# Delta-rule attention layer with short convolutions between low-rank expert feed-forwards

A Trainium2 kernel in raw Bass, and a series of changes to it. Each change is traced through the code, then its result is given.

The attention part runs 32 items (`NCK`: four head groups times eight chunks of 64 tokens) through a software pipeline in which every compute engine executes its own `slot(t)`. Inside a slot the names `im5`, `im4`, `nm1`, `n0`, `n1` and `n2` are the items `t + 5` down to `t - 2`, so each engine works on several items at different stages. TensorE forms the products in eight PSUM banks that serve several purposes in turn (bank 2 is both `F_BANK` and `DG_BANK`), ScalarE evaluates activations and copies PSUM out, Vector does convolutions, decays and sums, GpSimd forms block totals and the convolution history, and the sync queue moves weights and rows. Semaphores counted per item order the engines; `after(sem, count)` skips a count that is not positive and caps it at 32. A layer norm and an expert feed-forward run ahead of the pipeline.

## The inputs

The reference program's inputs, by name, type and shape:

~~~text
L0_attn_hidden_states: float32 [2, 512, 256]
L0_attn_Wq: float32 [256, 2048]
L0_attn_Wk: float32 [256, 2048]
L0_attn_Wv: float32 [256, 2048]
L0_attn_conv_q: float32 [4, 1, 2048]
L0_attn_conv_k: float32 [4, 1, 2048]
L0_attn_conv_v: float32 [4, 1, 2048]
L0_attn_Wb: float32 [256, 16]
L0_attn_Wfa: float32 [256, 128]
L0_attn_Wfb: float32 [128, 2048]
L0_attn_Wga: float32 [256, 128]
L0_attn_Wgb: float32 [128, 2048]
L0_attn_A_log: float32 [1, 1, 16, 1]
L0_attn_dt_bias: float32 [2048]
L0_attn_rms_scale: float32 [128]
L0_attn_Wo: float32 [2048, 256]
L0_ffn_W_base: float32 [256, 256]
L0_ffn_b_base: float32 [256]
L0_ffn_A_s: float32 [256, 16]
L0_ffn_B_s: float32 [16, 256]
L0_ffn_A_r: float32 [6, 256, 16]
L0_ffn_B_r: float32 [6, 16, 256]
L0_ffn_W_router: float32 [256, 6]
L0_ffn_b_router: float32 [6]
~~~

## The kernel

This version passes the check below. Parts that the changes do not touch are left out, as marked.

~~~python
from contextlib import ExitStack
import numpy as np
import concourse.bass as bass
from concourse import mybir
ALU = mybir.AluOpType
ACT = mybir.ActivationFunctionType
F32 = mybir.dt.float32
U8 = mybir.dt.uint8
AX = mybir.AxisListType
ds = bass.ds
P = 128
B, S, HID = 2, 512, 256
H, D = 16, 128
TAPS = 4
E, R, TOP = 6, 16, 2
T = B * S
C = 64
QUARTER = P // 4
NCH = S // C
KT = HID // P
G = 4
NG = H // G
UN = G * P
HU = UN // 2
LEVELS = [1 << l for l in range(C.bit_length() - 1)]
NL = len(LEVELS)
LN_EXP = "natural_log_exp_and_others"
SILU_TANH = "silu_and_others"
SOFTPLUS = "softplus"
EPS_L2, EPS_RMS, EPS_LN = 1e-6, 1e-5, 1e-5
SCALE = float(D) ** -0.5
RW = (1 + E) * R
NROW = RW + 1
DT = 3 * TAPS
ITEMS = G * B
HALF = NCH // 2
UC = G * C
HC = UC // 2
TT0, NMAT0, AQ0 = 0, 1, NL + 1
L_BANK = (7, 3, 0, 0, 6, 1)
Y_BANK = (None, 3, 4, 1, 5, 4)
TM_BANK = (None, 0, 3, 4, 5)
TT_BANK = (None, 7, 0, 6, 4, 2)
T0_BANK, DG_BANK, KT_BANK, VR_BANK, U_BANK, O_BANK, OT_BANK, WO_BANK = 0, 2, 6, 7, 3, 0, 4, 6
Q_BANK, K_BANK, NN_BANK, V_BANK, F_BANK, GT_BANK = 1, 5, 6, 7, 2, 4
FRONT_BANKS = (0, 3, 4)
TURN_BANKS = ((0, 2), (1, 3)), ((0, 2), FRONT_BANKS[0:2]), ((1, 2), (0, 4))
LOW_BANKS = (4, 5), (3, 5)
HW_BANKS = (6, 7), (7, 6)
S_BANK = 6
NCK = NG * NCH
PW = S // 2
def build(nc, a, out):
    ctx = ExitStack()
    with ctx:
        def sb(name, shape):
            return ctx.enter_context(nc.sbuf_tensor(name, shape, F32))
        def sems(names):
            return [ctx.enter_context(nc.semaphore(x)) for x in names.split()]
        psum = ctx.enter_context(nc.psum_tensor("psum", [P, 8, 512], F32))
        bank = [psum[:, i] for i in range(8)]
        ident = sb("ident", [P, P])
        id64 = sb("id64", [P, UC])
        ones = sb("ones", [P, P])
        masks = ctx.enter_context(nc.sbuf_tensor("masks", [P, NL, HU], U8))
        eps = sb("eps", [P, 2])
        eps_ln = sb("eps_ln", [P, HALF])
        rs, us, osq, og, oT, kst, vs, sp = (sb(x, [P, UN])[:, :] for x in "rs us osq og oT kst vs sp".split())
        sdec = sb("sdec", [P, B, UN])
        tmat = sb("tmat", [P, UC])[:, :]
        rows1, rows2 = rs[:, 0:P], rs[:, P:2 * P]
        sq = sb("sq", [P, 2, UN])
        rr = sb("rr", [P, 2, UN])
        rl = sb("rl", [P, UN])[:, :]
        pad = sb("pad", [P, 3, B, TAPS - 1 + PW])
        hist = sb("hist", [P, G, 3, B, TAPS - 1])
        chan = sb("chan", [P, DT + 1, H])
        rmsc = sb("rmsc", [P, 1])
        negA = sb("negA", [P, H])
        w_a = sb("w_a", [P, KT, RW + E])
        w_b = sb("w_b", [NROW, HID])
        w_base = sb("w_base", [P, KT, HID])
        brow = sb("brow", [P, E])
        below = sb("below", [P, E * E])
        x = sb("x", [P, NCH, HID])
        gate = sb("gate", [P, 2, G * D])
        hT = sb("hT", [P, KT, T])
        st = sb("st", [P, 5, NCH])
        lg = sb("lg", [P, NCH, E])
# ... lines 90 to 120 left out
        beta_rows = nc.dram_tensor("beta_rows", (NG * NCH, UN), F32, kind="Internal").ap()
# ... lines 122 to 134 left out
        in_small, in_ffn, in_low, stored = sems("in_small in_ffn in_low stored")
        ident_ready, pool_chain, dve_chain, act_chain = sems("ident_ready pool_chain dve_chain act_chain")
        rows_done, chan_ready = sems("rows_done chan_ready")
        ln_centred, ln_rstd, ln_ready, ln_tr, hT_act, hT_dve = sems("ln_centred ln_rstd ln_ready ln_tr hT_act hT_dve")
        f_low, f_sub, f_exp, f_hw, f_hwT, f_hwTs, f_out, x_ready = sems("f_low f_sub f_exp f_hw f_hwT f_hwTs f_out x_ready")
        low_done, low_copied, beta_done, beta_exp, beta_ready, beta_turned, beta_copied = sems("low_done low_copied beta_done beta_exp beta_ready beta_turned beta_copied")
        pool_free, early_squared = sems("pool_free early_squared")
        wos_ready, rms_chain = sems("wos_ready rms_chain")
        in_beta = sems("in_beta_even in_beta_odd")
        in_gate = sems("in_gate_even in_gate_odd")
        in_wo = sems("in_wo_even in_wo_odd")
        in_w = sems("in_w0 in_w1 in_w2 in_w3")
        beta_stored, = sems("beta_stored")
        conv0_done, conv1_done, conv2_done, conv3_done, dec_ready, decayed1 = sems(
            "conv0_done conv1_done conv2_done conv3_done dec_ready decayed1")
        decayed2, decayed3, decayed5, diag_done, diag_ready, f_done = sems(
            "decayed2 decayed3 decayed5 diag_done diag_ready f_done")
        gate_done, history_in, history_out, k_done, k_norm_ready, k_normed = sems(
            "gate_done history_in history_out k_done k_norm_ready k_normed")
        k_squared, kb_ready, kept0, kept1, kept2, kept4 = sems(
            "k_squared kb_ready kept0 kept1 kept2 kept4")
        kept5, kq_ready, kraw_ready, kst_done, kst_ready, level0_done = sems(
            "kept5 kq_ready kraw_ready kst_done kst_ready level0_done")
        level1_done, level2_done, level3_done, level4_done, level5_done, natural1_done = sems(
            "level1_done level2_done level3_done level4_done level5_done natural1_done")
# ... lines 160 to 167 left out
        sp_ready, state_ready, summed2, summed3, summed4, summed5 = sems(
            "sp_ready state_ready summed2 summed3 summed4 summed5")
        t0_done, t0_ready, totals1_ready, totals2_ready, turned1_done, turned1_ready = sems(
            "t0_done t0_ready totals1_ready totals2_ready turned1_done turned1_ready")
        turned2_done, turned2_ready, turned3_done, turned3_ready, turned4_done, turned4_ready = sems(
            "turned2_done turned2_ready turned3_done turned3_ready turned4_done turned4_ready")
        turned5_done, turned5_ready, turned_cleared, u_done, us_ready, v_conv2_done = sems(
            "turned5_done turned5_ready turned_cleared u_done us_ready v_conv2_done")
        v_conv3_done, v_copied, v_done, v_tapped, vs_ready, wo_done = sems(
            "v_conv3_done v_copied v_done v_tapped vs_ready wo_done")
        x_added, y1_done, y2_done, y3_done, y4_done, y5_done = sems(
            "x_added y1_done y2_done y3_done y4_done y5_done")
        block = ctx.enter_context(nc.Block())
        def tiles_of(i):
            return slice(i * HALF, (i + 1) * HALF)
        def normed(f, k):
            if f == 2 and k == 0:
                return early_hn
            return hn[:, tiles_of(k)]
        def by_batch(ap):
            return [ap[b].rearrange("(c i) d -> i c d", i=C) for b in range(B)]
        def chunk(buf, c):
            return buf[:, :, :, ds(c * C, C)]
        def gbi(ap):
            return ap.rearrange("p (g b i) -> p g b i", g=G, b=B)
        def gbi2(ap):
            return ap.rearrange("p a (m i) -> p a m i", i=C)
        def half_low(ap, h):
            return ap[:, :, h * PW:(h + 1) * PW]
        def two(ap):
            return ap.rearrange("p (b s) -> p b s", b=B)
        def head_of(i):
            return i // (2 * G) * G + i % G
        def half_of(ap, i):
            h = i // G % 2
            return ap[:, :, h * PW:(h + 1) * PW]
        def piece(t, i):
            return half_of(qkv[:, t, i % G], i)
        def tap_weight(t, tap, i):
            return chan[:, t * TAPS + tap, head_of(i):head_of(i) + 1]
        def totals(l):
            return (tots[l].rearrange("p (n t) -> p n t", t=2)[:, :, i] for i in range(2))
        def first_pairs(ap):
            pairs_of = ap.rearrange("p g b (n t) -> p (g b) n t", t=2)
            return (pairs_of[:, :, :, i] for i in range(2))
        def spread_pair(ap):
            return ap.rearrange("p (a g) b i -> p a (g b) i", a=1).broadcast_to((P, 2, G * B, C))
        def gd(ap):
            return ap.rearrange("p (g d) -> p g d", g=G)
        def half(ap, h, upper):
            if len(ap.shape) == 3:
                return ap.rearrange("p a (n t) -> p a n t", t=2 * h)[:, :, :, upper * h:upper * h + h]
            return ap.rearrange("p (n t) -> p n t", t=2 * h)[:, :, upper * h:upper * h + h]
        def blocks(ap, h):
            return ap.rearrange("p (n t) -> p n t", t=h)
        def unit(ap, u):
            return ap[:, u * P:(u + 1) * P]
        def rows(b):
            return slice(b * C, (b + 1) * C)
        def cell(ap, b, u):
            return ap[b * C:(b + 1) * C, u * C:(u + 1) * C]
        def quarter(b, j):
            return slice(b * C + j * QUARTER, b * C + (j + 1) * QUARTER)
        def block_of(ap, b, u, j):
            return ap[quarter(b, j), u * C + j * QUARTER:u * C + (j + 1) * QUARTER]
        def tokens(b, u):
            return slice(u * P + b * C, u * P + (b + 1) * C)
        def pair(first, second):
            return pairs[:, first:second + 1:second - first]
        def spread(ap, n):
            return ap.rearrange("p (m o) -> p m o", o=1).broadcast_to((ap.shape[0], ap.shape[1], n))
        N_FFN = 8 + KT - 1
        N_SMALL = 6
        N_LOW = 3
        @block.sync
        def _(eng):
# ... lines 244 to 258 left out
            TH = TAPS * H
# ... lines 260 to 275 left out
            def gate_weights(g):
                eng.dma_start(ggb[:, g % 2], a["Wgb"][:, ds(g * G * D, G * D)]).then_inc(in_gate[g % 2], 16)
            def output_weights(g):
                eng.dma_start(gwo[:, g % 2],
                              a["Wo"].rearrange("(h p) n -> p h n", p=P)[:, ds(g * G, G), :]).then_inc(in_wo[g % 2], 16)
# ... lines 281 to 286 left out
            for g in range(NG):
                eng.dma_start(beta_rows[g * NCH:(g + 1) * NCH, :].rearrange("c (u m) -> u c m", u=G),
                              beta16[g * G:(g + 1) * G, :].rearrange("u (c m) -> u c m", c=NCH)).then_inc(beta_stored, 16)
            eng.wait_ge(beta_stored, 16 * NG)
            for n in range(NCK):
                g, c = n // NCH, n % NCH
                if n >= 2:
                    eng.wait_ge(kb_ready, n - 1)
                eng.dma_start(bb[:, n % 2], beta_rows[n:n + 1, :].broadcast_to((P, UN))).then_inc(in_beta[n % 2], 16)
                if c < G and g + 1 < NG:
                    eng.wait_ge(f_done, n + G + 1)
                    head_weights(g + 1, c)
                if c == G and 1 <= g < NG - 1:
# ... lines 300 to 309 left out
        def move_hT(f, kt, i):
            src = bank[TURN_BANKS[f][i][kt]]
            if f == 1:
                return (hT[:, kt].rearrange("p (b c i) -> p c b i", b=B, c=NCH)[:, tiles_of(i)],
                        src[:, :].rearrange("p (c b i) -> p c b i", b=B, c=HALF))
            return hT[:, kt, i * 512:(i + 1) * 512], src[:, :]
        def base_of(j, c):
            return bank[TURN_BANKS[2 * j][c // HALF][c % HALF // 2]][:, (c % 2) * HID:(c % 2 + 1) * HID]
        @block.gpsimd
        def _(eng):
            eng.memset(ones[:, :], 1.0)
            for i, v in enumerate((EPS_L2, EPS_LN)):
                eng.memset(eps[:, i:i + 1], v)
            eng.memset(mhalf[:, :], -0.5)
            eng.memset(eps_ln[:, :], EPS_LN)
            eng.memset(eps_sum[:, :], EPS_RMS * D / (SCALE * SCALE))
            eng.memset(ident[:, :], 0.0).then_inc(pool_chain, 1)
            eng.wait_ge(pool_chain, 1)
            eng.affine_select(out=ident[:, :], in_=ident[:, :], compare_op=ALU.not_equal, fill=1.0,
                              base=0, pattern=[[-1, P]], channel_multiplier=1).then_inc(ident_ready, 1)
            eng.memset(fmasks, 1.0)
            eng.memset(pairs[:, :, :], 0.0).then_inc(pool_chain, 1)
            eng.wait_ge(pool_chain, 2)
            for b in range(B):
                eng.tensor_copy(
                    id64[rows(b), :].rearrange("p (u i) -> p u i", u=G),
                    ident[rows(b), rows(b)].rearrange("p (o i) -> p o i", o=1).broadcast_to((C, G, C))).then_inc(pool_chain, 1)
                eng.wait_ge(pool_chain, 3 + b)
            def level_mask(l, base, step, mult):
                h = LEVELS[l]
                v = fmasks[:, l, :].rearrange("p (n t) -> p n t", t=h)
                return eng.affine_select(out=v, in_=v, compare_op=ALU.is_ge, fill=0.0, base=base,
                                         pattern=[[step, P // (2 * h)], [0, h]], channel_multiplier=mult)
# ... lines 343 to 367 left out
            def after(sem, count):
                if count > 0:
                    eng.wait_ge(sem, min(count, NCK))
            def block_totals(p, l, first=None):
                if l:
                    lower, upper = totals(l)
                    return eng.tensor_tensor(tots[l + 1], lower, upper, ALU.mult)
                lower, upper = first_pairs(first)
                return eng.tensor_tensor(tots[1].rearrange("p (m n) -> p m n", m=G * B), lower, upper, ALU.mult)
            def clear_turned(p):
                for b in range(B):
                    last = eng.memset(tt[quarter(b, 1), p, :].rearrange("p (u i) -> p u i", i=C)[:, :, 0:QUARTER], 0.0)
                return last
            def history_in_of(i):
                if i // G % 2:
                    return eng.tensor_copy(pad[:, :, :, 0:TAPS - 1], hist[:, i % G])
                return eng.memset(pad[:, :, :, 0:TAPS - 1], 0.0)
            def slot(t):
# ... lines 386 to 404 left out
                if 0 <= n2 < NCK:
                    after(turned_cleared, n2 + 1)
                    after(osq_ready, n2 + 1)
                    eng.tensor_tensor(ssq[:, 1], ssq[:, 0], eps_sum[:, :], ALU.add).then_inc(rms_chain, 1)
                    eng.wait_ge(rms_chain, n2 + 1)
                    eng.tensor_tensor(ssq[:, 2], ssq[:, 1], mhalf[:, :], ALU.pow).then_inc(rms_ready, 1)
                if 0 <= im4 < NCK:
                    after(turned_cleared, im4 - 5)
                    if im4 <= 5:
                        after(v_conv3_done, im4)
                    history_in_of(im4).then_inc(history_in, 1)
                    after(turned_cleared, im4 - 5)
                    after(history_in, im4 + 1)
                    if im4 <= 5:
                        after(k_normed, im4 + 1)
                    if im4 <= 5:
                        after(v_copied, im4 + 1)
                    eng.tensor_copy(hist[:, im4 % G], pad[:, :, :, PW:]).then_inc(history_out, 1)
                if 0 <= nm1 < NCK:
                    after(turned_cleared, nm1 - 2)
                    after(decayed1, nm1)
                    after(dec_ready, nm1 + 4)
                    block_totals(q, 0, chunk(dec, nm1 % NCH)).then_inc(totals1_ready, 1)
            def early_inverse():
                eng.wait_ge(turned_cleared, NCK - 2)
                eng.wait_ge(early_squared, 1)
                eng.tensor_tensor(st[:, 3, tiles_of(0)], st[:, 2, tiles_of(0)], eps_ln[:, :], ALU.add).then_inc(pool_chain, 1)
                eng.wait_ge(pool_chain, 10)
                eng.tensor_tensor(st[:, 4, tiles_of(0)], st[:, 3, tiles_of(0)], mhalf[:, 0:HALF], ALU.pow).then_inc(ln_rstd, 1)
            for t in range(-5, NCK):
                slot(t)
            early_inverse()
            eng.wait_ge(ln_rstd, 5)
# ... lines 438 to 440 left out
        def _(eng):
            chain = [0]
            def link(ins):
                chain[0] += 1
                ins.then_inc(act_chain, 1)
                eng.wait_ge(act_chain, chain[0])
            def ln_scales(f, k):
# ... lines 448 to 452 left out
                link(eng.activation(st[:, 3, i], st[:, 2, i], ACT.Ln, bias=eps[:, 1:2], scale=1.0 / HID))
                eng.activation(st[:, 4, i], st[:, 3, i], ACT.Exp, scale=-0.5).then_inc(ln_rstd, 1)
            def ln_move(f, i):
                eng.wait_ge(ln_tr, 4 * f + 2 * i + 1)
                eng.activation(*move_hT(f, 0, i), ACT.Copy).then_inc(hT_act, 1)
            def ffn_exponent(j, i):
                eng.wait_ge(f_sub, 2 * j + i + 1)
                eng.activation(gt[:, tiles_of(i), :], lg[:, tiles_of(i), :], ACT.Exp).then_inc(f_exp, 1)
            def ffn_move(j, i):
                eng.wait_ge(f_hwT, 2 * j + i + 1)
                eng.activation(hwT[:, tiles_of(i), :].rearrange("p c t -> p (c t)"),
                               bank[HW_BANKS[j][i]][0:NROW, :], ACT.Copy).then_inc(f_hwTs, 1)
            eng.preload_act_table_set(LN_EXP)
            eng.wait_ge(ident_ready, 1)
# ... lines 467 to 480 left out
            def decay_low(h):
                eng.wait_ge(low_done, 1 + 2 * h)
                eng.activation(half_low(two(faT[:, :]), h), two(bank[FRONT_BANKS[2]]), ACT.Copy).then_inc(low_copied, 1)
            def gate_low(h):
                eng.wait_ge(low_done, 2 + 2 * h)
                eng.activation(gaT[:, tiles_of(h), :, :], bank[FRONT_BANKS[h]][:, :].rearrange("p (b c i) -> p c b i", b=B, i=C),
                               ACT.Copy).then_inc(low_copied, 1)
            def beta_exponent():
                eng.wait_ge(beta_done, 1)
                eng.activation(btok[:, :, :].rearrange("p c h -> p (c h)"), bank[FRONT_BANKS[2]][:, 0:NCH * H], ACT.Exp,
                               scale=-1.0).then_inc(beta_exp, 1)
            def beta_copies():
                for i in range(2):
                    eng.wait_ge(beta_turned, i + 1)
                    eng.activation(beta16[:, i * HALF * P:(i + 1) * HALF * P], bank[FRONT_BANKS[i]][0:H, :], ACT.Copy,
                                   scale=-1.0).then_inc(beta_copied, 1)
            def after(sem, count):
                if count > 0:
                    eng.wait_ge(sem, min(count, NCK))
            loaded = [LN_EXP]
            def table(name):
                if loaded[0] != name:
                    eng.preload_act_table_set(name)
                    loaded[0] = name
            def copy_natural(l):
                h = LEVELS[l]
                return eng.activation(half(tmat, h, 0), blocks(bank[TM_BANK[l]][:, 0:HC], h), ACT.Copy)
            def copy_turned(p, l):
                h = LEVELS[l]
                return eng.activation(half(tt[:, p], h, 1), blocks(bank[TT_BANK[l]][:, 0:HC], h), ACT.Copy)
            def inverse_norm(t):
                for h in range(2):
                    last = eng.activation(rr[rows(h), t], rl[rows(t)], ACT.Exp, scale=-0.5)
                return last
            def decay_state(p, n):
                for b in range(B):
                    for u in range(G if (n + 1) % NCH else 1):
                        last = eng.activation(unit(sdec[:, b], u), unit(state[:, b], u), ACT.Copy,
                                              scale=gamma[:, p, u * B + b:u * B + b + 1])
                return last
            def square_output():
                for u in range(G):
                    last = eng.activation(unit(osq, u), unit(bank[O_BANK], u), ACT.Square, accum_out=ssq[:, 0, u:u + 1])
                return last
            def scale_output():
                for u in range(G):
                    last = eng.activation(unit(og, u), unit(og, u), ACT.Copy, scale=ssq[:, 2, u:u + 1])
                return last
            def slot(t):
# ... lines 530 to 538 left out
                if 0 <= im4 < NCK:
                    after(vs_ready, im4 - 4)
                    eng.activation(piece(2, im4), two(bank[V_BANK]), ACT.Copy, scale=tap_weight(2, TAPS - 1, im4)).then_inc(v_tapped, 1)
                if 0 <= n1 < NCK:
                    after(natural3_done, n1 + 1)
                    copy_natural(3).then_inc(natural3_ready, 1)
                if 0 <= n2 < NCK:
                    if n2 >= 31:
                        after(o_done, n2 + 1)
                    square_output().then_inc(osq_ready, 1)
                    if n2 == NCK - 1:
                        ln_move(2, 0)
                    decay_state(p, n2).then_inc(sdec_ready, 1)
                if 0 <= n1 < NCK:
                    after(turned3_done, n1 + 1)
                    copy_turned(q, 3).then_inc(turned3_ready, 1)
                if 0 <= n2 < NCK:
                    after(og_ready, n2 + 1)
                    after(rms_ready, n2 + 1)
                    scale_output().then_inc(on_ready, 1)
                if 0 <= n1 < NCK:
                    after(natural4_done, n1 + 1)
                    copy_natural(4).then_inc(natural4_ready, 1)
                if 0 <= im4 < NCK:
                    if im4 == 0:
                        ln_move(1, 1)
                        decay_low(0)
                    if im4 == 1:
                        gate_low(0)
                        decay_low(1)
                    if im4 == 2:
                        gate_low(1)
                        beta_exponent()
                    if im4 == 3:
                        beta_copies()
                    if im4 == 0:
                        eng.wait_ge(chan_ready, 1)
                    table(SOFTPLUS)
                    after(f_done, im4 + 1)
                    eng.activation(sp, bank[F_BANK][:, :], ACT.Softplus,
                                   bias=chan[:, DT, head_of(im4):head_of(im4) + 1]).then_inc(sp_ready, 1)
                if 0 <= n0 < NCK:
                    if n0 <= 0:
                        after(t0_done, n0 + 1)
                    after(y5_done, n0)
                    eng.activation(tmat, bank[T0_BANK][:, 0:UC], ACT.Copy).then_inc(t0_ready, 1)
                if 0 <= n2 < NCK:
                    after(ot_done, n2 + 1)
                    eng.activation(oT, bank[OT_BANK][:, :], ACT.Copy).then_inc(ot_ready, 1)
                if 0 <= im5 < NCK:
                    if im5 <= 4:
                        after(q_done, im5 + 1)
                    eng.activation(sq[:, 0], bank[Q_BANK][:, :], ACT.Square)
                    if im5 <= 6:
                        after(k_done, im5 + 1)
                    eng.activation(sq[:, 1], bank[K_BANK][:, :], ACT.Square).then_inc(k_squared, 1)
                if 0 <= n1 < NCK:
                    after(kst_done, n1 + 1)
                    eng.activation(kst, bank[KT_BANK][:, :], ACT.Copy).then_inc(kst_ready, 1)
                    after(turned4_done, n1 + 1)
                    copy_turned(q, 4).then_inc(turned4_ready, 1)
                if 0 <= im4 < NCK:
                    table(LN_EXP)
                    after(sp_ready, im4 + 1)
                    eng.activation(half_of(dec[:, im4 % G], im4), two(sp), ACT.Exp, scale=negA[:, head_of(im4):head_of(im4) + 1]).then_inc(dec_ready, 1)
                if 0 <= n1 < NCK:
                    after(r_done, n1 + 1)
# ... lines 606 to 609 left out
                if 0 <= im5 < NCK:
                    table(LN_EXP)
                    if im5 <= 4:
                        after(norm_done, im5 + 1)
                    eng.activation(rl, bank[NN_BANK][:, :], ACT.Ln, bias=eps[:, 0:1]).then_inc(norm_ln, 1)
                if 0 <= n1 < NCK:
                    after(turned5_done, n1 + 1)
                    copy_turned(q, 5).then_inc(turned5_ready, 1)
                if 0 <= im5 < NCK:
                    table(LN_EXP)
                    after(norm_ln, im5 + 1)
                    inverse_norm(0).then_inc(q_norm_ready, 1)
                if 0 <= n0 < NCK:
                    after(turned1_done, n0 + 1)
                    copy_turned(p, 1).then_inc(turned1_ready, 1)
                if 0 <= n1 < NCK:
                    after(u_done, n1 + 1)
                    eng.activation(us, bank[U_BANK][:, :], ACT.Copy).then_inc(us_ready, 1)
                if 0 <= im5 < NCK:
                    table(LN_EXP)
                    inverse_norm(1).then_inc(k_norm_ready, 1)
                if 0 <= nm1 < NCK:
                    table(SILU_TANH)
                    after(conv3_done, nm1 + 4)
                    eng.activation(gbi(kraw[:, 0]), chunk(qkv[:, 1], nm1 % NCH), ACT.Silu).then_inc(kraw_ready, 1)
                if 0 <= n0 < NCK:
                    table(SILU_TANH)
                    after(gate_done, n0 + 1)
                    eng.wait_ge(beta_stored, 16 * NG)
                    eng.activation(gate[:, n0 % 2], bank[GT_BANK][:, :], ACT.Tanh, scale=0.5)
                    after(natural2_done, n0 + 1)
                    copy_natural(2).then_inc(natural2_ready, 1)
                    after(turned2_done, n0 + 1)
                    copy_turned(p, 2).then_inc(turned2_ready, 1)
                if 0 <= im5 < NCK:
                    after(v_conv3_done, im5)
                    if im5 <= 4:
                        after(v_done, im5 + 1)
                    eng.activation(pad[:, 2, :, TAPS - 1:], two(bank[V_BANK]), ACT.Copy).then_inc(v_copied, 1)
                if 0 <= nm1 < NCK:
                    table(SILU_TANH)
                    eng.activation(gbi(kraw[:, 1]), chunk(qkv[:, 0], nm1 % NCH), ACT.Silu).then_inc(qraw_ready, 1)
                if 0 <= n0 < NCK:
                    table(SILU_TANH)
                    eng.activation(gbi(vs), chunk(qkv[:, 2], n0 % NCH), ACT.Silu).then_inc(vs_ready, 1)
            eng.wait_ge(pool_free, 1)
            for t in range(-5, NCK - 1):
# ... lines 657 to 673 left out
        def _(eng):
            def keep_busy(count, to):
                for _ in range(count):
                    eng.matmul(bank[to][:, 0:UC], ones[:, :], id64[:, :], start=True, stop=True)
# ... lines 678 to 684 left out
            def ln_turned(f, i):
                eng.wait_ge(hT_act, 2 * f + i + 1)
                eng.wait_ge(hT_dve, 2 * f + i + 1)
# ... lines 688 to 693 left out
            def ffn_base(j, i):
                for c in range(i * HALF, (i + 1) * HALF):
                    for kt in range(KT):
                        eng.matmul(base_of(j, c), hT[:, kt, c * P:(c + 1) * P],
                                   w_base[:, kt, :], start=(kt == 0 and c % 2 == 0), stop=False, skip_group_check=True)
# ... lines 699 to 732 left out
            def low_rank(w, h, to):
                for kt in range(KT):
                    last = eng.matmul(two(bank[FRONT_BANKS[to]]), w[:, kt, :], half_low(two(hT[:, kt]), h),
                                      start=(kt == 0), stop=(kt == KT - 1))
                last.then_inc(low_done, 1)
# ... lines 738 to 751 left out
            def after(sem, count):
                if count > 0:
                    eng.wait_ge(sem, min(count, NCK))
# ... lines 755 to 760 left out
            def decay_columns(i):
                hh, h = i % G, i // G % 2
                return eng.matmul(two(bank[F_BANK]), gfb[:, hh * D:(hh + 1) * D],
                                  two(faT[:, :])[:, :, h * PW:(h + 1) * PW], start=True, stop=True)
            def gate_product(n):
                return eng.matmul(bank[GT_BANK][:, :], gaT[:, n % NCH].rearrange("p b i -> p (b i)"), ggb[:, n // NCH % 2],
                                  start=True, stop=True)
            def channel_sums():
                for t in range(2):
                    last = eng.matmul(bank[NN_BANK][rows(t), :], ones[:, 0:C], sq[:, t], start=True, stop=True)
                return last
# ... lines 772 to 821 left out
            def inverse_natural(p, l):
                h = LEVELS[l]
                o = bank[TM_BANK[l]][:, 0:HC].rearrange("p (u n t) -> p u n t", u=G, t=h)
                return block_products(o, l, tt[:, p], fmat[:, l - 1], 0)
# ... lines 826 to 835 left out
            def cells(every):
                both = [(u, b) for u in range(G) for b in range(B)]
                return both if every else both[-1:]
            def keys_state(p, n):
                for u, b in cells(n % NCH):
                    last = eng.matmul(unit(bank[VR_BANK], u)[rows(b), :], kq[:, p, 0, tokens(b, u)], unit(state[:, b], u),
                                      start=False, stop=True, skip_group_check=True)
                return last
# ... lines 844 to 861 left out
            def new_state(n):
                for u, b in cells((n + 1) % NCH):
                    last = eng.matmul(unit(bank[S_BANK + b], u), unit(kst, u)[rows(b), :], unit(us, u)[rows(b), :],
                                      start=True, stop=True)
                return last
            def turn_keys(p):
                for u in range(G):
                    last = eng.transpose(unit(bank[KT_BANK], u), unit(ks[:, p], u), ident[:, :])
                return last
# ... lines 871 to 875 left out
            def turn_output():
                for u in range(G):
                    last = eng.transpose(unit(bank[OT_BANK], u), unit(og, u), ident[:, :])
                return last
# ... lines 880 to 884 left out
            def slot(t):
# ... lines 886 to 929 left out
                if 0 <= n1 < NCK:
                    if n1 >= 31:
                        after(kept4, n1 + 1)
                    inverse_turned(q, 3).then_inc(turned3_done, 1)
                    after(natural3_ready, n1 + 1)
                    inverse_y(4).then_inc(y4_done, 1)
                if 0 <= im4 < NCK:
# ... lines 937 to 943 left out
                        low_rank(wga, 0, 0)
                        low_rank(wfa, 1, 2)
                    if im4 == 2:
                        low_rank(wga, 1, 1)
                        eng.wait_ge(low_copied, 3)
                        beta_columns()
                    if im4 == 3:
                        eng.wait_ge(low_copied, 4)
                        beta_turn()
                    if im4 == 4:
                        eng.wait_ge(low_copied, 3)
                    after(diag_ready, im4 - 3)
                    after(sp_ready, im4)
                    decay_columns(im4).then_inc(f_done, 1)
                if 0 <= im5 < NCK:
                    eng.wait_ge(in_w[im5 % G], 64 * (im5 // (2 * G)) + 64)
                    after(kept5, im5 - 5)
                    if im5 <= 4:
                        after(q_normed, im5)
                    columns(im5, 0, Q_BANK).then_inc(q_done, 1)
                if 0 <= n0 < NCK:
                    after(kept0, n0 + 1)
                    first_natural(p).then_inc(t0_done, 1)
                if 0 <= n1 < NCK:
                    after(summed4, n1 + 1)
# ... lines 969 to 1056 left out
        def _(eng):
            chain = [0]
            def link(ins):
                chain[0] += 1
                ins.then_inc(dve_chain, 1)
                eng.wait_ge(dve_chain, chain[0])
# ... lines 1063 to 1067 left out
            def ln_scale(f, k):
                i = tiles_of(k)
                eng.wait_ge(ln_rstd, 2 * f + k + 1)
                eng.tensor_tensor(normed(f, k), normed(f, k), spread(st[:, 4, i], HID), ALU.mult).then_inc(ln_ready, 1)
            def ln_move(f, i):
                eng.wait_ge(ln_tr, 4 * f + 2 * i + 2)
                eng.tensor_copy(*move_hT(f, 1, i)).then_inc(hT_dve, 1)
            def low_of(j, i):
                return bank[LOW_BANKS[j][i]][:, :].rearrange("p (c r) -> p c r", c=HALF)
            def ffn_logits(j, i):
                s = tiles_of(i)
                eng.wait_ge(f_low, 2 * j + i + 1)
                link(eng.tensor_tensor(lg[:, s, :], low_of(j, i)[:, :, RW:RW + E],
                                       brow[:, :].rearrange("p (o e) -> p o e", o=1).broadcast_to((P, HALF, E)), ALU.add))
                link(eng.tensor_reduce(sm[:, 0, s], lg[:, s, :], AX.X, ALU.max))
                eng.tensor_tensor(lg[:, s, :], lg[:, s, :], spread(sm[:, 0, s], E), ALU.subtract).then_inc(f_sub, 1)
            def ffn_gates(j, i):
# ... lines 1085 to 1101 left out
                eng.tensor_tensor(
                    hw[:, s, R:RW].rearrange("p c (e r) -> p c e r", e=E),
                    low_of(j, i)[:, :, R:RW].rearrange("p c (e r) -> p c e r", e=E),
                    gt[:, s, :].rearrange("p c (e o) -> p c e o", o=1).broadcast_to((P, HALF, E, R)), ALU.mult).then_inc(f_hw, 1)
            def ffn_add(j, k):
                for i in range(2 * k, 2 * k + 2):
# ... lines 1108 to 1113 left out
            def output_scale(g):
                eng.wait_ge(in_wo[g % 2], 16 * (g // 2) + 16)
                eng.tensor_scalar(gwo[:, g % 2], gwo[:, g % 2], rmsc[:, :], -0.5 * float(D) ** 0.5, ALU.mult, ALU.mult).then_inc(wos_ready, 1)
            eng.memset(psum[:, :, 0:UC], 0.0)
            for k in range(2):
                eng.wait_ge(in_x[k], 16 * B)
                ln_centre(0, k)
            for k in range(2):
                ln_scale(0, k)
            for k in range(2):
                ln_move(0, k)
            flat = chan[:, :, :].rearrange("p r h -> p (r h)")
            nrow2 = TAPS * H + H
            eng.wait_ge(rows_done, 1)
            eng.tensor_copy(flat[:, 0:P], bank[6][:, 0:P])
            eng.tensor_copy(flat[:, P:P + nrow2], bank[7][:, 0:nrow2])
            eng.tensor_copy(rmsc[:, :], bank[7][:, nrow2:nrow2 + 1]).then_inc(chan_ready, 1)
            eng.wait_ge(chan_ready, 1)
            eng.wait_ge(in_ffn, 16 * N_FFN)
            eng.wait_ge(pool_free, 1)
            ffn_logits(0, 0)
            ffn_gates(0, 0)
            ffn_logits(0, 1)
            ffn_gates(0, 1)
            for k in range(2):
                ffn_add(0, k)
                ln_centre(1, k)
            ln_scale(1, 0)
            ln_move(1, 0)
            ln_scale(1, 1)
            def beta_inverse():
                eng.wait_ge(beta_exp, 1)
                link(eng.tensor_scalar(btok[:, :, :], btok[:, :, :], 1.0, None, ALU.add))
                eng.reciprocal(btok[:, :, :], btok[:, :, :]).then_inc(beta_ready, 1)
            def after(sem, count):
                if count > 0:
                    eng.wait_ge(sem, min(count, NCK))
# ... lines 1151 to 1159 left out
            def conv_v(tap, i):
                return eng.scalar_tensor_tensor(out=piece(2, i), in0=pad[:, 2, :, tap:tap + PW], scalar=tap_weight(2, tap, i),
                                                in1=piece(2, i), op0=ALU.mult, op1=ALU.add)
            def inverse_sum(l):
                h = LEVELS[l]
                lower = [half(v, h, 0) for v in (fmat[:, l - 1], id64[:, :])]
                return eng.tensor_tensor(lower[0], lower[1], blocks(bank[Y_BANK[l]][:, 0:HC], h), ALU.add)
            def update_state(n):
                if n % NCH == NCH - 1:
                    return eng.memset(state[:, :, :], 0.0)
                return eng.tensor_tensor(state[:, :, :], sdec[:, :, :], psum[:, S_BANK:S_BANK + 2], ALU.add)
            def add_output(n):
                return eng.tensor_tensor(x[:, n % NCH, :], x[:, n % NCH, :], bank[WO_BANK][:, 0:HID], ALU.add)
# ... lines 1173 to 1196 left out
            def slot(t):
                p, q = t % 2, 1 - t % 2
                im5 = t + 5
                im4 = t + 4
                nm1 = t + 1
                n0 = t
                n1 = t - 1
                n2 = t - 2
                if 0 <= im4 < NCK:
                    after(conv0_done, im4 + 1)
                    conv(1, im4).then_inc(conv1_done, 1)
                    if im4 == 0:
                        ln_move(1, 1)
                    if im4 == 2:
                        beta_inverse()
                if 0 <= n0 < NCK:
                    after(y1_done, n0 + 1)
                    inverse_sum(1)
                    after(level2_done, n0 + 1)
                    keep_pairs(p, 2).then_inc(kept2, 1)
                    decays(p, 2).then_inc(decayed2, 1)
                if 0 <= im4 < NCK:
                    after(conv1_done, im4 + 1)
                    conv(2, im4).then_inc(conv2_done, 1)
                    conv_v(1, im4).then_inc(v_conv2_done, 1)
                if 0 <= n0 < NCK:
                    after(level3_done, n0 + 1)
                    keep_pairs(p, 3)
# ... lines 1225 to 1234 left out
                if 0 <= im5 < NCK:
                    after(conv3_done, im5)
                    after(q_norm_ready, im5 + 1)
                    if im5 <= 6:
                        after(history_out, im5)
                    eng.tensor_tensor(pad[:, 0, :, TAPS - 1:], two(bank[Q_BANK]), two(rr[:, 0]), ALU.mult).then_inc(q_normed, 1)
                if 0 <= im4 < NCK:
                    if im4 >= 31:
                        after(v_conv2_done, im4 + 1)
                    conv_v(2, im4).then_inc(v_conv3_done, 1)
                if 0 <= im5 < NCK:
                    after(k_norm_ready, im5 + 1)
                    eng.tensor_tensor(pad[:, 1, :, TAPS - 1:], two(bank[K_BANK]), two(rr[:, 1]), ALU.mult).then_inc(k_normed, 1)
                if 0 <= nm1 < NCK:
                    after(kraw_ready, nm1 + 1)
                    eng.wait_ge(in_beta[q], 16 * (nm1 // 2) + 16)
                    eng.tensor_tensor(ks[:, q], kraw[:, 0], bb[:, q], ALU.mult).then_inc(kb_ready, 1)
                if 0 <= n0 < NCK:
                    after(level4_done, n0 + 1)
# ... lines 1254 to 1257 left out
                if 0 <= nm1 < NCK:
                    after(os_done, nm1 - 1)
                    after(qraw_ready, nm1 + 1)
                    eng.tensor_tensor(gbi2(kq[:, q]), gbi2(kraw[:, :, :]), spread_pair(chunk(dec, nm1 % NCH)), ALU.mult).then_inc(kq_ready, 1)
                    after(diag_done, nm1 + 1)
                    eng.tensor_tensor(aq[:, q], id64[:, :], bank[DG_BANK][:, 0:UC], ALU.mult).then_inc(diag_ready, 1)
                if 0 <= n0 < NCK:
                    after(kept4, n0 + 1)
# ... lines 1266 to 1270 left out
                if 0 <= n1 < NCK:
                    after(osq_ready, n1 + 1)
                    eng.scalar_tensor_tensor(out=og, in0=gate[:, n1 % 2], scalar=1.0, in1=bank[O_BANK][:, :], op0=ALU.add, op1=ALU.mult).then_inc(og_ready, 1)
                if 0 <= nm1 < NCK:
                    after(diag_ready, nm1 + 1)
# ... lines 1276 to 1280 left out
                if 0 <= im5 < NCK:
# ... lines 1282 to 1285 left out
                    if im5 <= 3:
                        after(k_normed, im5 + 1)
                    conv(0, im5).then_inc(conv0_done, 1)
                if 0 <= n1 < NCK:
                    if n1 < NCK - 1:
# ... lines 1291 to 1325 left out
_PRE = {"L0_attn_hidden_states": "x"}
_INS = ["L0_attn_hidden_states", "L0_attn_Wq", "L0_attn_Wk", "L0_attn_Wv", "L0_attn_conv_q", "L0_attn_conv_k",
# ... lines 1328 to 1330 left out
def kernel(**inputs):
# ... lines 1332 to 1337 left out
    for name in _INS:
# ... lines 1339 to 1341 left out
        aps[short] = nc.dram_tensor(f"in_{name}", v.shape, _mybir.dt.from_np(v.dtype), kind="ExternalInput").ap()
    out = nc.dram_tensor("out", (B, S, HID), F32, kind="ExternalOutput").ap()
# ... lines 1344 to 1347 left out
~~~

## The check

Each version is built for the chip and then run in the instruction-level simulator with its race detector on. The run must end, and the outputs must be finite and agree with the reference within bounds. A version can fail by a data race (a PSUM bank conflict among them), a semaphore race, a deadlock, NaN or inf, wrong values, a read of memory that it has not written, or a refusal by the build. The simulator fills memory that was never written with NaN and refuses most reads of bytes that still belong to an earlier tile.

## Change 1, to the kernel above

~~~diff
--- before.py
+++ after.py
@@ -26,9 +26,9 @@
 NL = len(LEVELS)
 LN_EXP = "natural_log_exp_and_others"
 SILU_TANH = "silu_and_others"
-SOFTPLUS = "softplus"
 EPS_L2, EPS_RMS, EPS_LN = 1e-6, 1e-5, 1e-5
 SCALE = float(D) ** -0.5
+SOFT_MAX = 40.0
 RW = (1 + E) * R
 NROW = RW + 1
 DT = 3 * TAPS
@@ -65,7 +65,7 @@
         masks = ctx.enter_context(nc.sbuf_tensor("masks", [P, NL, HU], U8))
         eps = sb("eps", [P, 2])
         eps_ln = sb("eps_ln", [P, HALF])
-        rs, us, osq, og, oT, kst, vs, sp = (sb(x, [P, UN])[:, :] for x in "rs us osq og oT kst vs sp".split())
+        rs, us, osq, og, oT, kst, vs, zc, sp = (sb(x, [P, UN])[:, :] for x in "rs us osq og oT kst vs zc sp".split())
         sdec = sb("sdec", [P, B, UN])
         tmat = sb("tmat", [P, UC])[:, :]
         rows1, rows2 = rs[:, 0:P], rs[:, P:2 * P]
@@ -74,6 +74,8 @@
         rl = sb("rl", [P, UN])[:, :]
         pad = sb("pad", [P, 3, B, TAPS - 1 + PW])
         hist = sb("hist", [P, G, 3, B, TAPS - 1])
+        clip = sb("clip", [P, H])
+        soft_max = sb("soft_max", [P, 1])
         chan = sb("chan", [P, DT + 1, H])
         rmsc = sb("rmsc", [P, 1])
         negA = sb("negA", [P, H])
@@ -144,7 +146,7 @@
         in_gate = sems("in_gate_even in_gate_odd")
         in_wo = sems("in_wo_even in_wo_odd")
         in_w = sems("in_w0 in_w1 in_w2 in_w3")
-        beta_stored, = sems("beta_stored")
+        beta_stored, clip_ready = sems("beta_stored clip_ready")
         conv0_done, conv1_done, conv2_done, conv3_done, dec_ready, decayed1 = sems(
             "conv0_done conv1_done conv2_done conv3_done dec_ready decayed1")
         decayed2, decayed3, decayed5, diag_done, diag_ready, f_done = sems(
@@ -177,6 +179,8 @@
             "v_conv3_done v_copied v_done v_tapped vs_ready wo_done")
         x_added, y1_done, y2_done, y3_done, y4_done, y5_done = sems(
             "x_added y1_done y2_done y3_done y4_done y5_done")
+        z_clipped, z_exp, z_ln = sems(
+            "z_clipped z_exp z_ln")
         block = ctx.enter_context(nc.Block())
         def tiles_of(i):
             return slice(i * HALF, (i + 1) * HALF)
@@ -321,6 +325,7 @@
             for i, v in enumerate((EPS_L2, EPS_LN)):
                 eng.memset(eps[:, i:i + 1], v)
             eng.memset(mhalf[:, :], -0.5)
+            eng.memset(soft_max[:, :], SOFT_MAX)
             eng.memset(eps_ln[:, :], EPS_LN)
             eng.memset(eps_sum[:, :], EPS_RMS * D / (SCALE * SCALE))
             eng.memset(ident[:, :], 0.0).then_inc(pool_chain, 1)
@@ -422,7 +427,8 @@
                     eng.tensor_copy(hist[:, im4 % G], pad[:, :, :, PW:]).then_inc(history_out, 1)
                 if 0 <= nm1 < NCK:
                     after(turned_cleared, nm1 - 2)
-                    after(decayed1, nm1)
+                    if nm1 >= 29:
+                        after(decayed1, nm1)
                     after(dec_ready, nm1 + 4)
                     block_totals(q, 0, chunk(dec, nm1 % NCH)).then_inc(totals1_ready, 1)
             def early_inverse():
@@ -572,16 +578,22 @@
                     if im4 == 3:
                         beta_copies()
                     if im4 == 0:
-                        eng.wait_ge(chan_ready, 1)
-                    table(SOFTPLUS)
-                    after(f_done, im4 + 1)
-                    eng.activation(sp, bank[F_BANK][:, :], ACT.Softplus,
-                                   bias=chan[:, DT, head_of(im4):head_of(im4) + 1]).then_inc(sp_ready, 1)
+                        eng.wait_ge(clip_ready, 1)
+                    if im4 <= 4:
+                        after(f_done, im4 + 1)
+                    eng.activation(zc, bank[F_BANK][:, :], ACT.Relu, bias=clip[:, head_of(im4):head_of(im4) + 1], scale=-1.0).then_inc(z_clipped, 1)
+                    table(LN_EXP)
+                    after(z_clipped, im4 + 1)
+                    eng.activation(zc, zc, ACT.Exp, bias=soft_max[:, :], scale=-1.0).then_inc(z_exp, 1)
                 if 0 <= n0 < NCK:
                     if n0 <= 0:
                         after(t0_done, n0 + 1)
                     after(y5_done, n0)
                     eng.activation(tmat, bank[T0_BANK][:, 0:UC], ACT.Copy).then_inc(t0_ready, 1)
+                if 0 <= im4 < NCK:
+                    table(LN_EXP)
+                    after(z_exp, im4 + 1)
+                    eng.activation(sp, zc, ACT.Ln, bias=1.0).then_inc(z_ln, 1)
                 if 0 <= n2 < NCK:
                     after(ot_done, n2 + 1)
                     eng.activation(oT, bank[OT_BANK][:, :], ACT.Copy).then_inc(ot_ready, 1)
@@ -1129,6 +1141,7 @@
             eng.tensor_copy(flat[:, P:P + nrow2], bank[7][:, 0:nrow2])
             eng.tensor_copy(rmsc[:, :], bank[7][:, nrow2:nrow2 + 1]).then_inc(chan_ready, 1)
             eng.wait_ge(chan_ready, 1)
+            eng.tensor_scalar(clip[:, :], chan[:, DT, :], -1.0, SOFT_MAX, ALU.mult, ALU.add).then_inc(clip_ready, 1)
             eng.wait_ge(in_ffn, 16 * N_FFN)
             eng.wait_ge(pool_free, 1)
             ffn_logits(0, 0)
@@ -1209,6 +1222,8 @@
                         ln_move(1, 1)
                     if im4 == 2:
                         beta_inverse()
+                    after(z_ln, im4 + 1)
+                    eng.scalar_tensor_tensor(out=sp, in0=bank[F_BANK][:, :], scalar=chan[:, DT, head_of(im4):head_of(im4) + 1], in1=sp, op0=ALU.add, op1=ALU.max).then_inc(sp_ready, 1)
                 if 0 <= n0 < NCK:
                     after(y1_done, n0 + 1)
                     inverse_sum(1)
~~~

The Softplus activation becomes Relu, Exp and Ln through `zc` plus a Vector maximum into `sp`, and the waits on `f_done` and `decayed1` are limited to some slots. Two things are to be checked: whether past `im4` 4 another wait orders the Relu after the `decay_columns` that fills `F_BANK`, and whether the new `z_ln` wait on Vector closes no cycle with waits ScalarE meets before its Ln.

ScalarE meets `after(natural4_done, n1 + 1)` above the Relu from `n1` 0 on, which is `im4` 5. `inverse_natural` at level 4 reads `fmat[:, 3]`, which `inverse_sum(4)` fills, and TensorE waits for `summed4` below `decay_columns(im4)` in the same slot. The Trainium skill's TensorE page has matmuls complete in program order, so that count puts the fill of `F_BANK` first. `im4` 0 to 4 keep `f_done`.

Above the Ln stands the `tmat` copy that raises `t0_ready`; below that copy the Ln adds only ScalarE's own `z_exp`. Vector's next block waits for `y1_done`, a product of that `tmat`, so Vector already depended on ScalarE reaching the copy. For negative `n0`, `ln_move(1, 1)` and `beta_inverse()` stand above the `z_ln` wait, and `decay_columns` itself waits there for the previous item's `sp_ready`, raised a slot earlier. No circle closes.

`dec_ready` at `nm1 + 4` now follows Vector's maximum in slot `nm1 - 1`. The only instructions between it and `decays(p, 2)` are `inverse_sum(1)` and `keep_pairs(p, 2)`, so the level-1 reads precede it on a FIFO queue.

Verdict: it passes the check.

Result: the version passed the check.

## Change 2, on top of change 1

~~~diff
--- before.py
+++ after.py
@@ -965,7 +965,8 @@
                     if im4 == 4:
                         eng.wait_ge(low_copied, 3)
                     after(diag_ready, im4 - 3)
-                    after(sp_ready, im4)
+                    if im4 <= 3:
+                        after(sp_ready, im4)
                     decay_columns(im4).then_inc(f_done, 1)
                 if 0 <= im5 < NCK:
                     eng.wait_ge(in_w[im5 % G], 64 * (im5 // (2 * G)) + 64)
~~~

TensorE now waits on `sp_ready` before `decay_columns` only up to `im4` 3, and relies on the remaining `diag_ready` wait afterwards. Two things are to be checked: whether reaching `diag_ready` count `im4 - 3` implies that both ScalarE and Vector have finished reading the previous `F_BANK` contents, and whether the kept `sp_ready` wait covers every `im4` for which that count is not positive.

`diag_ready` is raised once per item by Vector's `aq` write, so count `im4 - 3` belongs to `nm1` equal to `im4 - 4`, which Vector runs in slot `im4 - 5`. Higher up in that slot stands Vector's maximum for item `im4 - 1`, which reads `bank[F_BANK]`. It waits for `z_ln` at `im4`, and ScalarE's Ln for that item follows the Relu, the other reader of `F_BANK`, through `z_exp` and `z_clipped`. The Trainium skill's PSUM page gives VectorE a strict FIFO queue, so at that count both reads of the previous contents are over. For `im4` 4 this is count 1, `nm1` 0, slot -1 and the maximum of item 3.

`after` skips counts that are not positive, and `im4 - 3` is not positive for `im4` 0 to 3. `if im4 <= 3` keeps `sp_ready` for those values, and item 0 has no predecessor. At `im4` 31 the count is 28, below the cap of 32. Every `decay_columns` stays behind its predecessor's readers.

Verdict: it passes the check.

Result: the version passed the check.

## Change 3, to the kernel above

~~~diff
--- before.py
+++ after.py
@@ -422,7 +422,8 @@
                     eng.tensor_copy(hist[:, im4 % G], pad[:, :, :, PW:]).then_inc(history_out, 1)
                 if 0 <= nm1 < NCK:
                     after(turned_cleared, nm1 - 2)
-                    after(decayed1, nm1)
+                    if nm1 >= 29:
+                        after(decayed1, nm1)
                     after(dec_ready, nm1 + 4)
                     block_totals(q, 0, chunk(dec, nm1 % NCH)).then_inc(totals1_ready, 1)
             def early_inverse():
@@ -512,6 +513,10 @@
                 for h in range(2):
                     last = eng.activation(rr[rows(h), t], rl[rows(t)], ACT.Exp, scale=-0.5)
                 return last
+            def first_taps(i):
+                for t in range(2):
+                    last = eng.activation(piece(t, i), pad[:, t, :, 0:PW], ACT.Copy, scale=tap_weight(t, 0, i))
+                return last
             def decay_state(p, n):
                 for b in range(B):
                     for u in range(G if (n + 1) % NCH else 1):
@@ -549,9 +554,6 @@
                     if n2 == NCK - 1:
                         ln_move(2, 0)
                     decay_state(p, n2).then_inc(sdec_ready, 1)
-                if 0 <= n1 < NCK:
-                    after(turned3_done, n1 + 1)
-                    copy_turned(q, 3).then_inc(turned3_ready, 1)
                 if 0 <= n2 < NCK:
                     after(og_ready, n2 + 1)
                     after(rms_ready, n2 + 1)
@@ -560,6 +562,12 @@
                     after(natural4_done, n1 + 1)
                     copy_natural(4).then_inc(natural4_ready, 1)
                 if 0 <= im4 < NCK:
+                    if im4 == 3:
+                        eng.wait_ge(beta_done, 1)
+                    after(k_normed, im4 + 1)
+                    after(history_in, im4 + 1)
+                    after(vs_ready, im4 - 4)
+                    first_taps(im4).then_inc(conv0_done, 1)
                     if im4 == 0:
                         ln_move(1, 1)
                         decay_low(0)
~~~

ScalarE gains `first_taps`, which increments `conv0_done`, and loses its `copy_turned(q, 3)`; the GpSimd wait on `decayed1` is limited to `nm1` 29 and later. Two things are to be checked: whether some instruction still copies the level-3 block into `tt` and increments `turned3_ready` for its waiters, and whether `conv0_done` rises once per item given the `conv(0, im5)` on Vector.

`copy_turned(q, 3).then_inc(turned3_ready, 1)` moved bank 6, `TT_BANK[3]`, into `tt`, and the diff removes it without adding it elsewhere. `turned3_done` still rises, while `turned3_ready` does not and the block stays out of `tt`. That is a fault, but it begins with `n1` 0, in slot 1. The lost `decayed1` wait first acts at `nm1` 1, in slot 0.

Vector still runs `conv(0, im5).then_inc(conv0_done, 1)`, tap 0 of item 0, in slot -5 behind `k_normed` 1. ScalarE's `first_taps(0)`, in slot -4, writes the same tap into `piece(0, 0)` and `piece(1, 0)` of `qkv`, behind `k_normed` 1, `history_in` 1 and a skipped `vs_ready`. Vector raises `k_normed` above its `conv(0, 0)`, and `history_in` comes from a GpSimd memset, so these counts order neither write behind the other.

`conv0_done` also rises twice per item, so `conv(1, 0)` can start at count 1 and lose its sum to the later tap. The two unordered writes of `qkv` occur at item 0, ahead of slots 0 and 1.

Verdict: it fails with a data race.

Result: the version failed with a data race.

~~~text
RaceCondition: Single-core race (core 0)
WRITE(qkv) without proper synchronization with prior op WRITE(qkv) which is Activation instruction #43, but this WRITE is only synchronized with Activation instructions through #42.
Prior Instruction I-1151 : ACT Activation wait:S[history_in]>=1 out=[dt.float32@qkv_set:[[12288, 128], [512, 2], [1, 256]]] in=[dt.float32@pad_set:[[1554, 128], [259, 2], [1, 256]], 0, dt.float32@chan_set:[[208, 128], [1, 1]], 0] func=ActivationFunctionType.Copy 
[cut]
~~~
